# A change to a kernel

A Trainium2 kernel in raw Bass. Each change is traced through the code before it is run; then its result is given, and at the end why.

## The inputs

From the reference program:

~~~python
kernel_name = 'mk_adaln_attn_ffn_d1_seqx_r8_685fd6'
~~~

The reference program's inputs, by name, type and shape:

~~~text
x: float32 [128, 32, 256]
cond_2048: float32 [128, 256]
L0_cond_W_ih: float32 [256, 768]
L0_cond_W_hh: float32 [256, 768]
L0_cond_b_ih: float32 [768]
L0_cond_b_hh: float32 [768]
L0_attn_Wq: float32 [256, 256]
L0_attn_bq: float32 [256]
L0_attn_Wk: float32 [256, 256]
L0_attn_bk: float32 [256]
L0_attn_Wv: float32 [256, 256]
L0_attn_bv: float32 [256]
L0_attn_Wo: float32 [256, 256]
L0_attn_bo: float32 [256]
L0_cond2_coupling: float32 [256, 256]
L0_cond2_bias: float32 [256]
L0_ffn_w_gate: float32 [832, 256]
L0_ffn_w_up: float32 [832, 256]
L0_ffn_w_down: float32 [256, 832]
~~~

## The kernel

This version passes the check below. Parts that the changes do not touch are left out, as marked.

~~~python
from contextlib import ExitStack
import concourse.bass as bass
from concourse import mybir
F32 = mybir.dt.float32
BF16 = mybir.dt.bfloat16
F32R = mybir.dt.float32r
ALU = mybir.AluOpType
ACT = mybir.ActivationFunctionType
X = mybir.AxisListType.X
T = 32
B = 128
NI = 832
NK = 7
DT = 0.01
EPSILON = 0.08
ALPHA = 0.7
BETA = 0.8
CLAMP = 20.0
MAGIC = 12582912.0
TINY = 1e-5
class Engine:
    def __init__(self, name, sem):
        self.name, self.sem, self.count, self.todo, self.seen = name, sem, 0, [], {}
    def __call__(self, make, *waits, inc=True):
        need = []
        for w in waits:
            if w is not None and self.seen.get(id(w[0]), 0) < w[1]:
                self.seen[id(w[0])] = w[1]
                need.append(w)
        if inc:
            self.count += 1
        self.todo.append((make, need, inc))
        return (self.sem, self.count)
    def run(self, eng):
        for make, need, inc in self.todo:
            for sem, value in need:
                eng.wait_ge(sem, value)
            ins = make(eng)
            if inc:
                ins.then_inc(self.sem, 1)
def build(nc, xT, condT, wih, whh, bih, bhh, wq, wk, wv, wo, bqkvo, coupT, cbias, wgT, wuT, wdT, out):
    h = DT
    c = h / 2
    K1 = EPSILON * c
    A = K1 * BETA
    SH = ALPHA / BETA
    with ExitStack() as ctx:
        def sb(name, shape, dt=F32):
            return ctx.enter_context(nc.sbuf_tensor(name, shape, dt))
        def sem(name):
            return ctx.enter_context(nc.semaphore(name))
        PS = ctx.enter_context(nc.psum_tensor("PS", [128, 8, 512], F32))
        x_s = sb("x_s", [128, 2, T * B])
        h_s = sb("h_s", [128, 2, T * B])
        q_s = sb("q_s", [128, 2, T * B])
# ... lines 56 to 59 left out
        wv_s = sb("wv_s", [128, 2, 256])
        part = sb("part", [128, 9216])
# ... lines 62 to 64 left out
        ba = sb("ba", [128, 4, 2])
        cb = sb("cb", [128, 2])
        ident = sb("ident", [128, 128])
# ... lines 68 to 72 left out
        big = sb("big", [128, 8256])
        s_pe, s_act, s_dve, s_pool = sem("s_pe"), sem("s_act"), sem("s_dve"), sem("s_pool")
        PE, AC, DV, PO = (Engine("tensor", s_pe), Engine("scalar", s_act),
                          Engine("vector", s_dve), Engine("gpsimd", s_pool))
        SP = Engine("sync", None)
        dma_sems = []
        def load(dst, src, *waits):
            s = sem(f"ld{len(dma_sems)}")
            dma_sems.append(s)
            SP(lambda e: e.dma_start(dst, src).then_inc(s, 16), *waits, inc=False)
            return (s, 16)
        kp = lambda d: d.rearrange("(k p) n -> p k n", p=128)
        xv = xT.rearrange("(k p) t b -> p k t b", p=128)
        halves = lambda a: a.rearrange("p (k n) -> p k n", k=2)
# ... lines 87 to 90 left out
        l_x = []
        def load_x(n, *waits):
            dst = x_s[:, :, n * 512:(n + 1) * 512].rearrange("p k (t b) -> p k t b", b=B)
            return [load(dst[:, k], xv[:, k, 4 * n:4 * n + 4, :], *waits) for k in range(2)]
        l_x.append(load_x(0))
        l_bi, l_bh = load(bi[:, :], bih), load(bh[:, :], bhh)
        l_whh = load(whh_s, kp(whh))
        l_cond = load(cond[:, :, :], kp(condT))
        l_ba = load(ba[:, :, :], bqkvo)
        l_wqk = [load(wqk_s[:, i], kp(w)) for i, w in enumerate((wq, wk))]
        l_wv = load(wv_s[:, :, :], kp(wv))
# ... lines 102 to 105 left out
        raw = lambda a: a.bitcast(F32R)
        wo_s = halves(wrk[:, 832:1344])
        coup = halves(h_s[:, 0, 832:1344])
# ... lines 109 to 114 left out
        t_id = PO(lambda e: e.affine_select(out=ident[:, :], in_=ident[:, :], compare_op=ALU.not_equal, fill=1.0,
                                            base=0, pattern=[[-1, 128]], channel_multiplier=1), t_i)
# ... lines 117 to 119 left out
        a_o = {}
        def quantise(i, src, dst, free, *loaded):
            t = {}
            def mean():
                t[0] = DV(lambda e: e.tensor_reduce(wsum[:, i:i + 1], src, X, ALU.add, apply_absolute_value=True),
                          *loaded)
                kept.append(keep)
            def keep():
                kept.clear()
                r = PE(lambda e: e.matmul(PS[:, 7, i:i + 1], ones[:, :], wsum[:, i:i + 1], start=True, stop=True),
                       t[0], t_o, a_o["free"])
                a_o["free"] = t[3] = DV(lambda e: e.tensor_scalar(wmean[:, i:i + 1], PS[:, 7, i:i + 1],
                                                                  1.0 / (NI * 256), TINY, ALU.mult, ALU.max), r)
            def scale():
                for f in list(kept):
                    f()
                r = DV(lambda e: e.reciprocal(wscale[:, i:i + 1], wmean[:, i:i + 1]), t[3])
                t[1] = DV(lambda e: e.tensor_scalar(dst, src, wscale[:, i:i + 1], 0.5, ALU.mult, ALU.is_gt), r, free())
            def lower():
                t[2] = DV(lambda e: e.tensor_scalar(src, src, wscale[:, i:i + 1], -0.5, ALU.mult, ALU.is_lt), t[1])
            def difference():
                t_wq[i] = DV(lambda e: e.tensor_tensor(dst, dst, src, ALU.subtract), t[2])
            return [mean, scale, lower, difference]
        t_wq = {}
        kept = []
        gi = big[:, 0:3072].rearrange("p (r m n) -> p r m n", r=2, m=6)
        g_r, g_u, g_az, g_z, g_o, g_zh, g_h0, g_h1 = (
            big[:, 3072 + 256 * i:3328 + 256 * i] for i in range(8))
        wih_hi, wih_lo = (halves(part[:, 1536 * i:1536 * (i + 1)]) for i in range(2))
        wqk_hi, wqk_lo = (part[:, 3072 + 1024 * i:4096 + 1024 * i].rearrange("p (w k n) -> p w k n", w=2, k=2)
                          for i in range(2))
        x_hi, x_lo = ([halves(part[:, at + 512 * r:at + 512 * (r + 1)]) for r in range(2)] for at in (5120, 6144))
        h_hi, h_lo = ([halves(part[:, at + 512 * r:at + 512 * (r + 1)]) for r in range(2)] for at in (7168, 8192))
        bulk_free = [None] * 5
        bulk_n = [0]
        def bulk(passes, n, evacuate, *waits):
            slot = bulk_n[0] % 5
            bulk_n[0] += 1
            p = PS[:, 3 + slot, 0:n]
            for i, (weight, moving) in enumerate(passes):
                t = PE(lambda e, i=i, w=weight, x=moving: e.matmul(p, w, x, start=i == 0, stop=i == len(passes) - 1),
                       bulk_free[slot], *waits, inc=i == len(passes) - 1)
            def later():
                bulk_free[slot] = evacuate(p, t)
                return bulk_free[slot]
            return later, t
        t_gi, t_xs, x_read = {}, {}, {}
        gi_read = [None, None]
        def split_x(n, c0, size, hi_engine, lo_engine):
            xs = x_s[:, :, n * 256 + c0:n * 256 + c0 + size]
            hi, lo = (a[n % 2][:, :, c0:c0 + size] for a in (x_hi, x_lo))
            r = hi_engine(lambda e: e.tensor_copy(raw(hi), xs), *l_x[n // 2], x_read.get(n - 2))
            t_xs[n] = lo_engine(lambda e: e.tensor_tensor(raw(lo), xs, hi, ALU.subtract), r)
        def gi_unit(n, m):
            ms, ns = slice(m * 128, (m + 1) * 128), slice(n * 256, (n + 1) * 256)
            if n == 0:
                passes = [(wih_s[:, k, ms], x_s[:, k, ns]) for k in range(2)]
                waits = [l_wih, *l_x[0]]
            else:
                passes = [(raw(w[:, k, ms]), raw(x[:, k, :])) for k in range(2)
                          for w, x in ((wih_lo, x_hi[n % 2]), (wih_hi, x_lo[n % 2]), (wih_hi, x_hi[n % 2]))]
                waits = [t_wih, t_xs[n]]
            later, x_read[n] = bulk(passes, 256,
                                    lambda p, t: AC(lambda e: e.activation(gi[:, n % 2, m, :], p, ACT.Identity,
                                                                           bias=bg[:, m:m + 1]),
                                                    t, t_bg, gi_read[n % 2]), *waits)
            def evac():
                t_gi[n] = later()
            return evac
        t_h = {}
        h_read = {}
        def qk_unit(j, i):
            w, m = divmod(i, 2)
            ms = slice(m * 128, (m + 1) * 128)
            dst = (q_s, k_s)[w][:, m, :].rearrange("p (b t) -> p t b", t=T)[:, 2 * j:2 * j + 2, :]
            lo, hi = h_lo[j % 2], h_hi[j % 2]
            passes = [(raw(a[:, k, ms]), raw(x[:, k, :])) for k in range(2)
                      for a, x in ((wqk_lo[:, w], hi), (wqk_hi[:, w], lo), (wqk_hi[:, w], hi))]
            later, h_read[j] = bulk(passes, 256,
                                    lambda p, t: DV(lambda e: e.tensor_scalar(
                                        dst, p.rearrange("p (t b) -> p t b", t=2), ba[:, w, m:m + 1], None, ALU.add),
                                        t, l_ba), t_wqk, t_hs[2 * j + 1])
            return later
        t_wh = DV(lambda e: e.tensor_copy(raw(wih_hi), wih_s), l_wih)
        for m in range(6):
            gi_unit(0, m)()
        split_x(1, 0, 256, DV, DV)
        t_wih = DV(lambda e: e.tensor_tensor(raw(wih_lo), wih_s, wih_hi, ALU.subtract), t_wh)
        r = DV(lambda e: e.tensor_copy(raw(wqk_hi), wqk_s), *l_wqk)
        t_wqk = DV(lambda e: e.tensor_tensor(raw(wqk_lo), wqk_s, wqk_hi, ALU.subtract), r)
        t_hs = {}
        hprev = lambda k: cond[:, k, :]
        hfull = cond[:, :, :]
        tk_prev = t_wz = None
        hb = h_s[:, :, :].rearrange("p k (b t) -> p k b t", t=T)
        t_hp = l_cond
        t_ar = t_az = t_u = None
        PR, PN, PZ = PS[:, 0, 0:256], PS[:, 1, 0:256], PS[:, 2, 0:256]
        two = lambda a: a.rearrange("p (m n) -> p m n", m=2)
        t_oz = None
        t_qk = None
        for t in range(T):
# ... lines 222 to 224 left out
            for name, bank, m0, free in (("r", 0, 0, t_ar), ("n", 1, 4, t_u), ("z", 2, 2, t_az)):
                for m in range(2):
                    for k in range(2):
                        tk[name] = PE(lambda e, bank=bank, m=m, m0=m0, k=k, hp=hprev: e.matmul(
                            PS[:, bank, m * 128:(m + 1) * 128], whh_s[:, k, (m0 + m) * 128:(m0 + m + 1) * 128],
                            hp(k), start=k == 0, stop=k == 1), free, t_hp, l_whh, inc=(m, k) == (1, 1))
            if t % 2 == 0:
                todo = [[(gi_unit, n + 1, 3 * i + m) for m in range(3) if n < 15] +
                        [(qk_unit, n - 1, 2 * i + m) for m in range(2) if n > 0] for i in range(2)]
            evacs = [f(*a) for f, *a in todo[t % 2]]
            t_ar = DV(lambda e, g=gis: e.tensor_tensor(two(g_r), two(PR), g[:, 0:2], ALU.add), tk["r"], t_gi[n])
            t_r = AC(lambda e: e.activation(g_r, g_r, ACT.Sigmoid), t_ar)
            t_az = DV(lambda e, g=gis: e.tensor_tensor(two(g_az), two(PZ), g[:, 2:4], ALU.add), tk["z"], t_oz)
            t_z = AC(lambda e: e.activation(g_z, g_az, ACT.Sigmoid), t_az)
            t_oz = AC(lambda e: e.activation(g_o, g_az, ACT.Sigmoid, scale=-1.0), t_az)
            t_zh = PO(lambda e, hf=hfull: e.tensor_tensor(two(g_zh), two(g_z), hf, ALU.mult), t_z, t_hp)
            for m in range(2):
                t_u = DV(lambda e, m=m: e.scalar_tensor_tensor(
                    g_u[:, m * 128:(m + 1) * 128], PN[:, m * 128:(m + 1) * 128], bh[:, 4 + m:5 + m],
                    g_r[:, m * 128:(m + 1) * 128], ALU.add, ALU.mult), t_r, tk["n"])
            t_v = DV(lambda e, g=gis: e.tensor_tensor(two(g_u), two(g_u), g[:, 4:6], ALU.add), t_u)
            gi_read[n % 2] = t_v
            t_n = AC(lambda e: e.activation(g_u, g_u, ACT.Tanh), t_v)
            for f in evacs[:2]:
                t_qk = f()
            evacs = evacs[2:]
            t_a = DV(lambda e: e.tensor_tensor(g_u, g_u, g_o, ALU.mult), t_n, t_oz)
            hnew = two((g_h0, g_h1)[t % 2])
            t_hp = DV(lambda e, hn=hnew: e.tensor_tensor(hn, two(g_u), two(g_zh), ALU.add), t_a, t_zh,
                      t_h.get(t - 2), tk_prev)
            tk_prev = tk["z"]
            t_h[t] = PO(lambda e, hn=hnew, t=t: e.tensor_copy(hb[:, :, :, t], hn), t_hp)
            if evacs:
                t_qk = evacs.pop(0)()
            hi, lo = (a[t // 2 % 2][:, :, t % 2 * B:(t % 2 + 1) * B] for a in (h_hi, h_lo))
            r = AC(lambda e, hn=hnew, hi=hi: e.activation(raw(hi), hn, ACT.Copy), t_hp, h_read.get(t // 2 - 2))
            t_hs[t] = (DV if t == T - 1 else PO)(lambda e, hn=hnew, hi=hi, lo=lo: e.tensor_tensor(raw(lo), hn, hi, ALU.subtract), r)
            hprev = lambda k, hn=hnew: hn[:, k]
            hfull = hnew
            for f in evacs:
                t_qk = f()
            if n < 14:
                split_x(n + 2, t % 2 * B, B, DV, PO)
        for i in range(4):
            t_qk = qk_unit(15, i)()
        l_wo = load(wo_s, kp(wo), tk["z"])
        Vs = [big[:, 1024 * r:1024 * (r + 1)].rearrange("p (g n) -> p g n", g=4) for r in range(2)]
        PT = [big[:, 2048 + 2048 * r:4096 + 2048 * r].rearrange("p (u n) -> p u n", u=16) for r in range(2)]
        Sc, Sm, Ee, Pn = (big[:, 6144 + 512 * i:6656 + 512 * i].rearrange("p (u n) -> p u n", u=16)
                          for i in range(4))
        mx, sm, ri = (big[:, 8192 + 16 * i:8208 + 16 * i] for i in range(3))
        t_old = [t_hp, gi_read[0], gi_read[1], t_oz, t_h[T - 1], t_hs[T - 1], h_read[15]]
        t_zero = [PO(lambda e, r=r: e.memset(PT[r][:, :, :], 0.0), *t_old) for r in range(2)]
        banks = PS[:, 0:4, :].rearrange("p g n -> p (g n)").rearrange("p (u n) -> p u n", u=16)
        feats = PS[:, 5:7, :].rearrange("p g n -> p (g n)").rearrange("p (g k n) -> p g k n", g=4, k=2)
        bc = lambda v: v.rearrange("p (u o) -> p u o", o=1).broadcast_to([128, 16, 32])
        quads = [slice(32 * j, 32 * j + 32) for j in range(4)]
        a_S, a_V, a_Vp, a_sc, a_sm, a_e, a_p, a_PT, a_pv, a_F = ({} for _ in range(10))
        def unit(g, hd):
            return (hd % 2) * 8 + g * 2 + hd // 2
        def a_scores(i):
            for g in range(4):
                for hd in range(4):
                    a, kk, cc, u = 64 * (hd % 2), hd // 2, (4 * i + g) * 128, unit(g, hd)
                    a_S[i] = PE(lambda e, a=a, kk=kk, cc=cc, u=u: e.matmul(
                        PS[:, u // 4, u % 4 * 128:(u % 4 + 1) * 128], q_s[a:a + 64, kk, cc:cc + 128],
                        k_s[a:a + 64, kk, cc:cc + 128], start=True, stop=True),
                        t_qk, t_az, bulk_free[0], a_sc.get(i - 1), inc=hd == 3 and g == 3)
        def a_values(i, hf):
            for g in (2 * hf, 2 * hf + 1):
                for k in range(2):
                    r = PE(lambda e, k=k, g=g: e.matmul(
                        PS[:, 4, (g % 2) * 256:(g % 2) * 256 + 256], h_s[:, k, (4 * i + g) * 128:(4 * i + g + 1) * 128],
                        wv_s[:, k, :], start=k == 0, stop=k == 1), a_V.get("free"), t_h[T - 1], bulk_free[1],
                        l_wv, inc=k == 1)
            a_Vp[i, hf] = r
        def a_keep_values(i, hf):
            a_V["free"] = a_V[i] = AC(lambda e: e.activation(
                Vs[i % 2][:, 2 * hf:2 * hf + 2, :].rearrange("p g n -> p (g n)"), PS[:, 4, :], ACT.Copy),
                a_Vp[i, hf], a_pv.get(i - 2), *t_old)
        def a_keep_scores(i):
            for r in quads:
                a_sc[i] = AC(lambda e, r=r: e.activation(Sc[r], banks[r, :, r], ACT.Copy, scale=0.5),
                             a_S[i], a_sm.get(i - 1), *t_old)
        def a_maximum(i):
            r = DV(lambda e: e.tensor_reduce(mx, Sc, X, ALU.max), a_sc[i], *t_old)
            a_sm[i] = DV(lambda e: e.tensor_tensor(Sm, Sc, bc(mx), ALU.subtract), r, a_e.get(i - 1))
        def a_exp(i):
            a_e[i] = AC(lambda e: e.activation(Ee, Sm, ACT.Exp), a_sm[i], a_p.get(i - 1))
        def a_normal(i):
            r = DV(lambda e: e.tensor_reduce(sm, Ee, X, ALU.add), a_e[i])
            r = DV(lambda e: e.reciprocal(ri, sm), r)
            a_p[i] = DV(lambda e: e.tensor_tensor(Pn, Ee, bc(ri), ALU.mult), r)
        def a_turn(i):
            for r in quads:
                a_PT[i] = DV(lambda e, r=r: e.transpose(PT[i % 2][r, :, r], Pn[r, :, :]), a_p[i], t_zero[i % 2],
                             a_pv.get(i - 2))
        def a_feats(i):
            for g in range(4):
                for hd in range(4):
                    a, off = 64 * (hd % 2), ((g % 2) * 2 + hd // 2) * 128
                    a_pv[i] = PE(lambda e, a=a, g=g, hd=hd, off=off: e.matmul(
                        PS[a:a + 64, 5 + g // 2, off:off + 128], Vs[i % 2][:, g, hd * 64:(hd + 1) * 64],
                        PT[i % 2][:, unit(g, hd), :], start=True, stop=True),
                        a_PT[i], a_V[i], a_F.get(i - 1), bulk_free[2], bulk_free[3], inc=hd == 3 and g == 3)
        def a_keep_feats(i):
            for kk in range(2):
                a_F[i] = AC(lambda e, kk=kk: e.activation(
                    q_s[:, kk, i * 512:(i + 1) * 512].rearrange("p (g n) -> p g n", g=4), feats[:, :, kk, :],
                    ACT.Identity, bias=ba[:, 2, kk:kk + 1]), a_pv[i], a_S[i])
        def a_project(i, m):
            for f in list(kept):
                f()
            for k in range(2):
                r = PE(lambda e, k=k: e.matmul(
                    PS[:, 7, :], wo_s[:, k, m * 128:(m + 1) * 128], q_s[:, k, i * 512:(i + 1) * 512],
                    start=k == 0, stop=k == 1), a_F[i], a_o.get("free"), bulk_free[4], l_wo, inc=k == 1)
            a_o[i, m] = r
        a_add_last = [None]
        def a_add(i, m):
            xd = x_s[:, m, :].rearrange("p (t b) -> p t b", b=B)[:, :, 16 * i:16 * i + 16]
            a_add_last[0] = a_o["free"] = DV(lambda e: e.scalar_tensor_tensor(
                xd, PS[:, 7, :].rearrange("p (b t) -> p t b", t=T), ba[:, 3, m:m + 1], xd,
                ALU.add, ALU.add), a_o[i, m])
        steps = []
        def step():
            if steps:
                steps.pop(0)()
        for i in range(10):
            now, one, two_ = i < 8, 0 <= i - 1 < 8, 0 <= i - 2 < 8
            if now:
                a_scores(i)
                a_values(i, 0)
            if two_:
                a_project(i - 2, 0)
            if now:
                a_keep_scores(i)
                a_keep_values(i, 0)
# ... lines 363 to 374 left out
            if now:
                a_turn(i)
            if one:
                a_feats(i - 1)
                a_keep_feats(i - 1)
            step()
            if i == 3:
                l_coup = load(coup, kp(coupT), a_Vp[3, 1])
                part_of = lambda a: halves(a[:, 0:2 * NI])
                l_w = [load(part_of(stages[0]), kp(wgT), a_S[3]), load(part_of(stages[1]), kp(wuT), a_S[3])]
                wdv = stages[2].rearrange("p (k n) -> p k n", k=NK)
                l_wd = [load(wdv[:, 0:6], wdT[0:768, :].rearrange("(k p) n -> p k n", p=128), a_Vp[3, 1]),
                        load(wdv[0:64, 6], wdT[768:832, :], a_Vp[3, 1])]
                t_wz = DV(lambda e: e.memset(stages[2][64:128, 1536:1792], 0.0), a_Vp[3, 1])
                flat = lambda a: a.rearrange("p k n -> p (k n)")
                steps = (quantise(0, stages[0][:, 0:2 * NI], flat(wg_q), lambda: tk["z"], l_w[0]) +
                         quantise(1, stages[1][:, 0:2 * NI], flat(wu_q), lambda: a_Vp[3, 1], l_w[1]) +
                         quantise(2, stages[2], flat(wd_q), lambda: a_Vp[4, 1], t_wz, *l_wd))
        t_x1 = a_add_last[0]
        while steps:
            step()
        t_cb = DV(lambda e: e.tensor_scalar(cb[:, :], cb[:, :], SH, None, ALU.subtract), l_cb)
        x1_bank, x1_done, t_dd = {}, {}, {}
        def x1_turn(n):
            bank = 2 + n % 4
            for j in range(4):
                r = PE(lambda e, j=j: e.transpose(
                    PS[:, bank, j * 128:(j + 1) * 128], x_s[:, j % 2, (2 * n + j // 2) * B:(2 * n + j // 2 + 1) * B],
                    ident[:, :]), t_x1, x1_bank.get(n % 4), t_id, a_sc[7], a_V[7], a_F[7], inc=j == 3)
            x1_done[n] = r
        def x1_keep(n):
            bank = 2 + n % 4
            dst = x1n[:, 2 * n:2 * n + 2, :].rearrange("p t d -> p (t d)")
            x1_bank[n % 4] = AC(lambda e: e.activation(dst, PS[:, bank, :], ACT.Copy), x1_done[n], a_S[7], t_wq[0], t_wq[1])
        def drive(n):
            for k in range(2):
                t_dd[n] = AC(lambda e, k=k: e.activation(
                    x_s[:, k, n * 512:(n + 1) * 512], x_s[:, k, n * 512:(n + 1) * 512], ACT.Identity,
                    bias=cb[:, k:k + 1]), t_cb, x1_done[2 * n + 1])
        for n in (0, 1):
            x1_turn(n)
        drive(0)
        for n in (0, 1):
            x1_keep(n)
        def PQ(make, *waits):
            return PO(make, *waits, (s_pool, PO.count))
        pos = [0]
        areas = [q_s[:, :, :].rearrange("p k n -> p (k n)"),
                 h_s[:, :, :].rearrange("p k n -> p (k n)")[:, 2240:8192], big[:, :]]
        sizes = [8192, 5952, 8256]
        def take(n):
            if pos[0] + n > sizes[0]:
                areas.pop(0)
                sizes.pop(0)
                pos[0] = 0
            at = pos[0]
            pos[0] += n
            return areas[0][:, at:at + n]
        qn = [take(256) for _ in range(3)]
        pn = [take(256) for _ in range(2)]
        qs = [take(256) for _ in range(3)]
        th = [take(256) for _ in range(2)]
        sq = [take(256) for _ in range(2)]
        w_ = [take(256) for _ in range(2)]
        G = [take(256) for _ in range(2)]
        m1, B1, B2, u3, B3, u4, Z, qu = (take(256) for _ in range(8))
        s1, s3, pa, pz = take(256), take(256), take(256), take(256)
        qf = take(256)
        ob = [take(256) for _ in range(2)]
        sg, hN, hf = take(NI), take(NI), take(NI)
        coups = [take(512).rearrange("p (k n) -> p k n", k=2) for _ in range(3)]
        idents = {}
        for name in ("q2", "Z", "q3"):
            idents[name] = take(128)
        idents["1"] = ident[:, :]
        sm_ = take(32)
        mag = take(2)
        qi = take(128).bitcast(BF16)
        qiT = [take(128).bitcast(BF16).rearrange("p (k n) -> p k n", k=2) for _ in range(2)]
        hq = take(NI // 2).bitcast(BF16)
        hqT = take(NK * 64).bitcast(BF16).rearrange("p (k n) -> p k n", k=NK)
        n2 = 1 - A + A * A
        pc = 1 - (A / 3) * (1 + 2 * (1 - A) + 2 * n2 + (1 - 2 * A * n2))
        qc = (K1 / 3) - (A / 3) * (2 * K1 - 2 * A * K1 + 2 * A * A * K1)
        cA, cB, cC = coups
        t_old = (s_act, AC.count)
        t_mag = DV(lambda e: e.memset(mag, MAGIC), t_old, (s_pe, PE.count))
        for dst, f in ((cA, c), (cB, 2 * c), (cC, c / 3)):
            t_cp = DV(lambda e, dst=dst, f=f: e.tensor_scalar(dst, coup, f, None, ALU.mult), l_coup, t_mag)
        for name, f in (("q2", -2 * c * K1), ("Z", -1 / 3), ("q3", (2 - 2 * c * K1) / 3)):
            t_cp = DV(lambda e, name=name, f=f: e.tensor_scalar(idents[name], ident[:, :], f, None, ALU.mult), t_id)
        condf = cond[:, :, :].rearrange("p k n -> p (k n)")
        t_q = DV(lambda e: e.tensor_copy(qn[2], condf), t_mag)
        t_p_ = DV(lambda e: e.tensor_scalar(pn[1], condf, SH, None, ALU.subtract), t_mag)
        q, p = qn[2], pn[1]
        t_G = PQ(lambda e: e.tensor_tensor(two(G[0]), x_s[:, :, 0:B], two(pn[1]), ALU.subtract), t_p_, t_dd[0])
        L = {}
        F = [{} for _ in range(T)]
        def scales(src, base, w0, n, ready, keep):
            col = lambda i, n=1: sm_[:, base + i:base + i + n]
            t = {}
            def biggest():
                t[0] = DV(lambda e: e.tensor_reduce(col(0), src, X, ALU.max, apply_absolute_value=True), ready())
            def inverse():
                t[1] = DV(lambda e: e.tensor_scalar(col(0), col(0), TINY, 1.0 / 127.0, ALU.max, ALU.mult), t[0])
            def scale():
                t[2] = DV(lambda e: e.reciprocal(col(1), col(0)), t[1])
            def factors():
                t[3] = DV(lambda e: e.tensor_scalar(col(2, n), wmean[:, w0:w0 + n], col(0), None, ALU.mult), t[1])
                keep(t[0], t[2], t[3])
# ... lines 485 to 489 left out
        def f_turn_q(t):
            for k in range(2):
                r = PE(lambda e, k=k: e.transpose(pq[:, k * 128:(k + 1) * 128], qn[t % 3][:, k * 128:(k + 1) * 128],
                                                  ident[:, :]), F[t]["q"], L.get("qf"), L.get("qiT"), inc=k == 1)
            L["b6"] = L["qn", t % 3] = r
        def f_scale_q(t):
            def keep(read, s1, d1):
                F[t]["s1"], F[t]["d1"] = s1, d1
            b6 = L["b6"]
            parts = scales(pq, 4 * (t % 4), 0, 2, lambda: b6, keep)
            def biggest():
                parts[0]()
                L["sc"] = (s_dve, DV.count)
            return [biggest] + parts[1:]
        def f_mult_q(t):
            L["qf"] = F[t]["qf"] = AC(lambda e: e.activation(
                qf, pq, ACT.Identity, scale=sm_[:, 4 * (t % 4) + 1:4 * (t % 4) + 2], bias=mag[:, 0:1]),
                F[t]["s1"], t_mag, L.get("qi"), L["b6"])
        def f_round_q(t):
            L["qi"] = F[t]["qi"] = DV(lambda e: e.tensor_scalar(qi, qf, MAGIC, None, ALU.subtract), F[t]["qf"],
                                      L.get("qiTp"))
        def f_turn_qi(t):
            for k in range(2):
                r = PE(lambda e, k=k: e.transpose(pqi[:, k * 128:(k + 1) * 128], qi[:, k * 128:(k + 1) * 128],
                                                  identb[:, :]), F[t]["qi"], L["qf"], L["sc"], t_idb, inc=k == 1)
            L["b6"] = L["qiTp"] = r
        def f_keep_qi(t):
            L["qiT"] = F[t]["qiT"] = AC(lambda e: e.activation(
                qiT[t % 2], pqi.rearrange("p (k n) -> p k n", k=2), ACT.Copy), L["b6"], L.get("sc"),
                L.get(("up", t % 2)))
        def f_gate(t):
            for s in range(2):
                for k in range(2):
                    r = PE(lambda e, s=s, k=k: e.matmul(pg[:, s], qiT[t % 2][:, k, :],
                                                        wg_q[:, k, s * 416:(s + 1) * 416],
                                                        start=k == 0, stop=k == 1),
                           F[t]["qiT"], L.get("sg"), x1_bank[0], x1_bank[1], inc=(s, k) == (1, 1))
            F[t]["g"] = r
        def f_silu(t):
            L["sg"] = F[t]["sg"] = AC(lambda e: e.activation(
                half(sg), pg, ACT.Silu, scale=sm_[:, 4 * (t % 4) + 2:4 * (t % 4) + 3]), F[t]["g"], F[t]["d1"],
                L.get("hN"))
        def f_up(t):
            for s in range(2):
                for k in range(2):
                    r = PE(lambda e, s=s, k=k: e.matmul(pu[:, s], qiT[t % 2][:, k, :],
                                                        wu_q[:, k, s * 416:(s + 1) * 416],
                                                        start=k == 0, stop=k == 1),
                           F[t]["qiT"], L.get("hN"), x1_bank[2], x1_bank[3], inc=(s, k) == (1, 1))
            F[t]["u"] = L["up", t % 2] = r
        def f_mult_h(t):
            L["hN"] = F[t]["hN"] = DV(lambda e: e.scalar_tensor_tensor(
                half(hN), pu, sm_[:, 4 * (t % 4) + 3:4 * (t % 4) + 4], half(sg), ALU.mult, ALU.mult),
                F[t]["u"], F[t]["sg"], L.get("hf"))
        def f_scale_h(t):
            def keep(read, s2, d2):
                F[t]["s2"], F[t]["d2"] = s2, d2
            return scales(hN, 16 + 4 * (t % 4), 2, 1, lambda: F[t]["hN"], keep)
        def f_mult_hs(t):
            L["hf"] = F[t]["hf"] = AC(lambda e: e.activation(
                hf, hN, ACT.Identity, scale=sm_[:, 17 + 4 * (t % 4):18 + 4 * (t % 4)], bias=mag[:, 0:1]),
                F[t]["s2"], L.get("hq"))
        def f_round_h(t):
            L["hq"] = F[t]["hq"] = AC(lambda e: e.activation(hq, hf, ACT.Copy, bias=-MAGIC), F[t]["hf"],
                                      L.get("hqTp"))
        def f_turn_h(t):
            for k in range(NK):
                n = min(128, NI - k * 128)
                r = PE(lambda e, k=k, n=n: e.transpose(ph[0:n, k * 128:(k + 1) * 128], hq[:, k * 128:k * 128 + n],
                                                       identb[:, :]), F[t]["hq"], L.get("o"), inc=k == NK - 1)
            F[t]["hqTp"] = L["hqTp"] = r
        def f_keep_h(t):
            AC(lambda e: e.activation(hqT[:, 0:6, :], ph[:, 0:768].rearrange("p (k n) -> p k n", k=6), ACT.Copy),
               F[t]["hqTp"], L.get("down"))
            F[t]["hqT"] = AC(lambda e: e.activation(hqT[0:64, 6, :], ph[0:64, 768:896], ACT.Copy))
        def f_down(t):
            for k in range(NK):
                n = min(128, NI - k * 128)
                r = PE(lambda e, k=k, n=n: e.matmul(po, hqT[0:n, k, :], wd_q[0:n, k, :],
                                                    start=k == 0, stop=k == NK - 1), F[t]["hqT"], inc=k == NK - 1)
            F[t]["down"] = L["down"] = r
        def f_out(t):
            o = ob[t % 2]
            L["o"] = DV(lambda e: e.scalar_tensor_tensor(o, po, sm_[:, 18 + 4 * (t % 4):19 + 4 * (t % 4)],
                                                         x1n[:, t, :], ALU.mult, ALU.add),
                        F[t]["down"], F[t]["d2"], L.get(("out", t % 2)))
            SP(lambda e: e.dma_start(out[:, t, :], o).then_inc(s_out[t % 2], 16), L["o"], inc=False)
            L["out", t % 2] = (s_out[t % 2], 16 * (t // 2 + 1))
        s_out = [sem("s_out0"), sem("s_out1")]
        PLAN = {"v": {1: f_scale_q, 4: f_round_q, 10: f_mult_h, 11: f_scale_h, 17: f_out},
                "a": {2: f_mult_q, 6: f_keep_qi, 8: f_silu, 12: f_mult_hs, 13: f_round_h, 15: f_keep_h},
                "p": {0: f_turn_q, 5: f_turn_qi, 7: f_gate, 9: f_up, 14: f_turn_h, 16: f_down}}
        def fillers(engine, slot, among=()):
            mine = []
            for k in sorted(PLAN[engine], reverse=True):
                tile, rest = divmod(slot - k, 4)
                if rest == 0 and 1 <= tile <= T:
                    f = PLAN[engine][k]
                    mine += f(tile - 1) if f in (f_scale_q, f_scale_h) else [lambda f=f, tile=tile: f(tile - 1)]
            among = list(among)
            while mine or among:
                for todo in (among, mine):
                    if todo:
                        todo.pop(0)()
# ... lines 594 to 596 left out
        R = {}
        for t in range(T):
# ... lines 599 to 601 left out
            for s in range(4):
# ... lines 603 to 611 left out
                V = {}
                def stt(name, out, x, f, y, *waits, op=ALU.mult, then=ALU.add):
                    def go():
                        V[name] = DV(lambda e: e.scalar_tensor_tensor(out, x, f, y, op, then),
                                     *[w() if callable(w) else w for w in waits])
                    return go
                sub = 3.0 if s < 3 else 3.0 + 3.0 / c
# ... lines 619 to 624 left out
                elif s == 2:
                    mains = [stt("Z1", Z, u4, -c, q, t_u4, R.get("Z")), cubic,
                             stt("Z", Z, qs[0], -(1 + 2 * c * K1 * A), Z, lambda: V["Z1"])]
                else:
                    def clip_p(px=px):
                        V["p"] = DV(lambda e: e.tensor_scalar(px, pz, CLAMP - SH, -CLAMP - SH, ALU.min, ALU.max),
                                    R["qp", (t - 1) % 3], V["pz"])
                    mains = [stt("pz", pz, qs[2], K1 / 3, pa, t_pa, tq[1]), cubic, clip_p]
                fillers("v", slot, mains)
                if s == 0:
                    bases = [("1", B1, V["B1"])]
                    t_B2 = V["B2"]
                elif s == 1:
                    bases = [("1", B2, t_B2)]
                    t_B3 = V["B3"]
                elif s == 2:
                    bases = [("1", B3, t_B3), ("q2", qs[0], t_q2)]
                    t_Z = V["Z"]
                    R["Z1"] = V["Z1"]
                else:
                    bases = [("Z", Z, t_Z), ("q3", qs[1], t_q3)]
                def add(m, i, n, w, x, *waits):
                    return PE(lambda e: e.matmul(PS[:, m, 0:128], w, x[:, 0:128], start=i == 0, stop=i == n - 1),
                              *waits, ps_read[m] if i == 0 else None, inc=i == n - 1)
                cm = lambda a, m: a[:, m * 128:(m + 1) * 128]
                n = 2 + len(bases)
# ... lines 651 to 684 left out
                if s == 1:
                    t_q3 = nt[1]
                def linear(dst, x, f, y, *waits):
                    r = PQ(lambda e: e.tensor_scalar(s3, x, f, 0.0, ALU.mult, ALU.add), *waits)
                    return r, PQ(lambda e: e.tensor_tensor(dst, s3, y, ALU.add))
                if s == 0:
# ... lines 691 to 718 left out
        for slot in range(4 * T, 4 * T + 18):
            for engine in "vap":
                fillers(engine, slot)
        SP(lambda e: e.wait_ge(s_out[0], 16 * 16), inc=False)
        SP(lambda e: e.wait_ge(s_out[1], 16 * 16), inc=False)
        block = ctx.enter_context(nc.Block())
        for E in (PE, AC, DV, PO, SP):
            def body(eng, E=E):
                E.run(eng)
            {"tensor": block.tensor, "scalar": block.scalar, "vector": block.vector, "gpsimd": block.gpsimd,
             "sync": block.sync}[E.name](body)
def kernel(x, cond_2048, L0_cond_W_ih, L0_cond_W_hh, L0_cond_b_ih, L0_cond_b_hh, L0_attn_Wq, L0_attn_bq,
# ... lines 731 to 736 left out
    def cols(b):
        return np.asarray(b).reshape(-1, 128).T
# ... lines 739 to 751 left out
    args = [nc.dram_tensor(k, v.shape, mb.dt.from_np(v.dtype), kind="ExternalInput").ap() for k, v in arrays.items()]
    out = nc.dram_tensor("out", (128, 32, 256), mb.dt.float32, kind="ExternalOutput").ap()
# ... lines 754 to 757 left out
~~~

## The check

Each version is built for the chip and then run in the instruction-level simulator with its race detector on. The run must end, and the outputs must be finite and agree with the reference within bounds. A version can fail by a data race, a semaphore race, a deadlock, NaN or inf, wrong values, a read of memory that it has not written, or a refusal by the build. The simulator fills memory that was never written with NaN and refuses most reads of bytes that still belong to an earlier tile. The race detector takes semaphore waits and drains, with what follows from them, as order. Queue order serves between TensorE's matmuls and transposes, except in the row-tile case below; on another engine it does not order a compute instruction's write after an earlier compute instruction's read, whatever the distance. It also counts as data races, when nothing orders them, two engines on one PSUM bank and 32-partition quadrant, reads included; two matmuls from different row tiles of one tiling mode into one bank and quadrant; and two Pool instructions in which different Q7 cores both read or both write the same 16 partitions, the cores being counted from each operand's start partition. A wait on an engine's compute instruction covers its earlier compute instructions. Most reads of SBUF or PSUM bytes last written under another tensor's name are refused, padding included.

## Change 1, to the kernel above

~~~diff
--- before.py
+++ after.py
@@ -138,7 +138,7 @@
             def lower():
                 t[2] = DV(lambda e: e.tensor_scalar(src, src, wscale[:, i:i + 1], -0.5, ALU.mult, ALU.is_lt), t[1])
             def difference():
-                t_wq[i] = DV(lambda e: e.tensor_tensor(dst, dst, src, ALU.subtract), t[2])
+                t_wq[i] = PO(lambda e: e.tensor_tensor(dst, dst, src, ALU.subtract), t[2])
             return [mean, scale, lower, difference]
         t_wq = {}
         kept = []
@@ -198,7 +198,7 @@
             later, h_read[j] = bulk(passes, 256,
                                     lambda p, t: DV(lambda e: e.tensor_scalar(
                                         dst, p.rearrange("p (t b) -> p t b", t=2), ba[:, w, m:m + 1], None, ALU.add),
-                                        t, l_ba), t_wqk, t_hs[2 * j + 1])
+                                        t, l_ba), t_wqk, t_hs[2 * j], t_hs[2 * j + 1])
             return later
         t_wh = DV(lambda e: e.tensor_copy(raw(wih_hi), wih_s), l_wih)
         for m in range(6):
@@ -234,40 +234,51 @@
             evacs = [f(*a) for f, *a in todo[t % 2]]
             t_ar = DV(lambda e, g=gis: e.tensor_tensor(two(g_r), two(PR), g[:, 0:2], ALU.add), tk["r"], t_gi[n])
             t_r = AC(lambda e: e.activation(g_r, g_r, ACT.Sigmoid), t_ar)
-            t_az = DV(lambda e, g=gis: e.tensor_tensor(two(g_az), two(PZ), g[:, 2:4], ALU.add), tk["z"], t_oz)
-            t_z = AC(lambda e: e.activation(g_z, g_az, ACT.Sigmoid), t_az)
-            t_oz = AC(lambda e: e.activation(g_o, g_az, ACT.Sigmoid, scale=-1.0), t_az)
-            t_zh = PO(lambda e, hf=hfull: e.tensor_tensor(two(g_zh), two(g_z), hf, ALU.mult), t_z, t_hp)
             for m in range(2):
                 t_u = DV(lambda e, m=m: e.scalar_tensor_tensor(
                     g_u[:, m * 128:(m + 1) * 128], PN[:, m * 128:(m + 1) * 128], bh[:, 4 + m:5 + m],
                     g_r[:, m * 128:(m + 1) * 128], ALU.add, ALU.mult), t_r, tk["n"])
             t_v = DV(lambda e, g=gis: e.tensor_tensor(two(g_u), two(g_u), g[:, 4:6], ALU.add), t_u)
-            gi_read[n % 2] = t_v
             t_n = AC(lambda e: e.activation(g_u, g_u, ACT.Tanh), t_v)
+            t_az = DV(lambda e, g=gis: e.tensor_tensor(two(g_az), two(PZ), g[:, 2:4], ALU.add), tk["z"], t_oz)
+            gi_read[n % 2] = t_az
+            t_z = AC(lambda e: e.activation(g_z, g_az, ACT.Sigmoid), t_az)
+            t_oz = AC(lambda e: e.activation(g_o, g_az, ACT.Sigmoid, scale=-1.0), t_az)
+            t_zh = DV(lambda e, hf=hfull: e.tensor_tensor(two(g_zh), two(g_z), hf, ALU.mult), t_z, t_hp)
             for f in evacs[:2]:
                 t_qk = f()
             evacs = evacs[2:]
             t_a = DV(lambda e: e.tensor_tensor(g_u, g_u, g_o, ALU.mult), t_n, t_oz)
             hnew = two((g_h0, g_h1)[t % 2])
             t_hp = DV(lambda e, hn=hnew: e.tensor_tensor(hn, two(g_u), two(g_zh), ALU.add), t_a, t_zh,
-                      t_h.get(t - 2), tk_prev)
+                      t_h.get(t - 2), t_hs.get(t - 2), tk_prev)
             tk_prev = tk["z"]
             t_h[t] = PO(lambda e, hn=hnew, t=t: e.tensor_copy(hb[:, :, :, t], hn), t_hp)
             if evacs:
                 t_qk = evacs.pop(0)()
             hi, lo = (a[t // 2 % 2][:, :, t % 2 * B:(t % 2 + 1) * B] for a in (h_hi, h_lo))
             r = AC(lambda e, hn=hnew, hi=hi: e.activation(raw(hi), hn, ACT.Copy), t_hp, h_read.get(t // 2 - 2))
-            t_hs[t] = (DV if t == T - 1 else PO)(lambda e, hn=hnew, hi=hi, lo=lo: e.tensor_tensor(raw(lo), hn, hi, ALU.subtract), r)
+            t_hs[t] = (DV if t == T - 1 else PO)(
+                lambda e, hn=hnew, hi=hi, lo=lo: e.tensor_tensor(raw(lo), hn, hi, ALU.subtract), r)
             hprev = lambda k, hn=hnew: hn[:, k]
             hfull = hnew
             for f in evacs:
                 t_qk = f()
             if n < 14:
                 split_x(n + 2, t % 2 * B, B, DV, PO)
+        def split(hi, lo, src, *waits):
+            r = DV(lambda e: e.tensor_copy(raw(hi), src), *waits)
+            return DV(lambda e: e.tensor_tensor(raw(lo), src, hi, ALU.subtract), r)
+        cut = lambda at, n: halves(part[:, at:at + n])
+        v_hi, v_lo = ([cut(at, 1024), cut(at + 2048, 1024)] for at in (0, 1024))
+        wv_hi, wv_lo, wo_hi, wo_lo = cut(5120, 512), cut(5632, 512), cut(8192, 512), cut(8704, 512)
+        f_hi, f_lo = cut(6144, 1024), cut(7168, 1024)
+        l_wo = load(wo_s, kp(wo), tk["z"])
         for i in range(4):
             t_qk = qk_unit(15, i)()
-        l_wo = load(wo_s, kp(wo), tk["z"])
+        t_wv = split(wv_hi, wv_lo, wv_s[:, :, :], l_wv, x_read[15])
+        a_hs = {0: split(v_hi[0], v_lo[0], h_s[:, :, 0:512], t_h[T - 1], x_read[15])}
+        t_wo = split(wo_hi, wo_lo, wo_s, l_wo, h_read[15])
         Vs = [big[:, 1024 * r:1024 * (r + 1)].rearrange("p (g n) -> p g n", g=4) for r in range(2)]
         PT = [big[:, 2048 + 2048 * r:4096 + 2048 * r].rearrange("p (u n) -> p u n", u=16) for r in range(2)]
         Sc, Sm, Ee, Pn = (big[:, 6144 + 512 * i:6656 + 512 * i].rearrange("p (u n) -> p u n", u=16)
@@ -290,13 +301,19 @@
                         PS[:, u // 4, u % 4 * 128:(u % 4 + 1) * 128], q_s[a:a + 64, kk, cc:cc + 128],
                         k_s[a:a + 64, kk, cc:cc + 128], start=True, stop=True),
                         t_qk, t_az, bulk_free[0], a_sc.get(i - 1), inc=hd == 3 and g == 3)
+        def a_split(i):
+            src, hi, lo = h_s[:, :, i * 512:(i + 1) * 512], v_hi[i % 2], v_lo[i % 2]
+            r = PO(lambda e: e.tensor_copy(raw(hi), src), t_h[T - 1], h_read[15], a_Vp.get((i - 2, 1)))
+            a_hs[i] = PO(lambda e: e.tensor_tensor(raw(lo), src, hi, ALU.subtract), r)
         def a_values(i, hf):
+            hi, lo = v_hi[i % 2], v_lo[i % 2]
             for g in (2 * hf, 2 * hf + 1):
-                for k in range(2):
-                    r = PE(lambda e, k=k, g=g: e.matmul(
-                        PS[:, 4, (g % 2) * 256:(g % 2) * 256 + 256], h_s[:, k, (4 * i + g) * 128:(4 * i + g + 1) * 128],
-                        wv_s[:, k, :], start=k == 0, stop=k == 1), a_V.get("free"), t_h[T - 1], bulk_free[1],
-                        l_wv, inc=k == 1)
+                passes = [(x[:, k, g * 128:(g + 1) * 128], w[:, k, :]) for k in range(2)
+                          for x, w in ((lo, wv_hi), (hi, wv_lo), (hi, wv_hi))]
+                for n, (x, w) in enumerate(passes):
+                    r = PE(lambda e, n=n, g=g, x=x, w=w: e.matmul(
+                        PS[:, 4, (g % 2) * 256:(g % 2) * 256 + 256], raw(x), raw(w), start=n == 0, stop=n == 5),
+                        a_V.get("free"), bulk_free[1], t_wv, a_hs[i], inc=n == 5)
             a_Vp[i, hf] = r
         def a_keep_values(i, hf):
             a_V["free"] = a_V[i] = AC(lambda e: e.activation(
@@ -328,17 +345,24 @@
                         PT[i % 2][:, unit(g, hd), :], start=True, stop=True),
                         a_PT[i], a_V[i], a_F.get(i - 1), bulk_free[2], bulk_free[3], inc=hd == 3 and g == 3)
         def a_keep_feats(i):
+            four = lambda a, kk: a[:, kk, :].rearrange("p (g n) -> p g n", g=4)
             for kk in range(2):
-                a_F[i] = AC(lambda e, kk=kk: e.activation(
-                    q_s[:, kk, i * 512:(i + 1) * 512].rearrange("p (g n) -> p g n", g=4), feats[:, :, kk, :],
-                    ACT.Identity, bias=ba[:, 2, kk:kk + 1]), a_pv[i], a_S[i])
+                r = AC(lambda e, kk=kk: e.activation(raw(four(f_hi, kk)), feats[:, :, kk, :], ACT.Identity,
+                                                     bias=ba[:, 2, kk:kk + 1]),
+                       a_pv[i], a_o.get((i - 1, 1)), h_read[15], x_read[15])
+            for kk in range(2):
+                a_F[i] = DV(lambda e, kk=kk: e.scalar_tensor_tensor(
+                    raw(four(f_lo, kk)), feats[:, :, kk, :], ba[:, 2, kk:kk + 1], four(f_hi, kk),
+                    ALU.add, ALU.subtract), r)
         def a_project(i, m):
             for f in list(kept):
                 f()
-            for k in range(2):
-                r = PE(lambda e, k=k: e.matmul(
-                    PS[:, 7, :], wo_s[:, k, m * 128:(m + 1) * 128], q_s[:, k, i * 512:(i + 1) * 512],
-                    start=k == 0, stop=k == 1), a_F[i], a_o.get("free"), bulk_free[4], l_wo, inc=k == 1)
+            ms = slice(m * 128, (m + 1) * 128)
+            passes = [(w[:, k, ms], x[:, k, :]) for k in range(2)
+                      for w, x in ((wo_lo, f_hi), (wo_hi, f_lo), (wo_hi, f_hi))]
+            for n, (w, x) in enumerate(passes):
+                r = PE(lambda e, n=n, w=w, x=x: e.matmul(PS[:, 7, :], raw(w), raw(x), start=n == 0, stop=n == 5),
+                       a_F[i], a_o.get("free"), bulk_free[4], t_wo, inc=n == 5)
             a_o[i, m] = r
         a_add_last = [None]
         def a_add(i, m):
@@ -346,6 +370,25 @@
             a_add_last[0] = a_o["free"] = DV(lambda e: e.scalar_tensor_tensor(
                 xd, PS[:, 7, :].rearrange("p (b t) -> p t b", t=T), ba[:, 3, m:m + 1], xd,
                 ALU.add, ALU.add), a_o[i, m])
+        pos = [0]
+        h_all = h_s[:, :, :].rearrange("p k n -> p (k n)")
+        areas = [h_all[:, 2240:4096], h_all[:, 5888:8192], q_s[:, :, :].rearrange("p k n -> p (k n)"), big[:, :]]
+        def take(n):
+            if pos[0] + n > areas[0].shape[1]:
+                areas.pop(0)
+                pos[0] = 0
+            at = pos[0]
+            pos[0] += n
+            return areas[0][:, at:at + n]
+        coups = [take(512).rearrange("p (k n) -> p k n", k=2) for _ in range(3)]
+        idents = {}
+        for name in ("q2", "Z", "q3"):
+            idents[name] = take(128)
+        idents["1"] = ident[:, :]
+        n2 = 1 - A + A * A
+        pc = 1 - (A / 3) * (1 + 2 * (1 - A) + 2 * n2 + (1 - 2 * A * n2))
+        qc = (K1 / 3) - (A / 3) * (2 * K1 - 2 * A * K1 + 2 * A * A * K1)
+        cA, cB, cC = coups
         steps = []
         def step():
             if steps:
@@ -353,6 +396,8 @@
         for i in range(10):
             now, one, two_ = i < 8, 0 <= i - 1 < 8, 0 <= i - 2 < 8
             if now:
+                if i < 7:
+                    a_split(i + 1)
                 a_scores(i)
                 a_values(i, 0)
             if two_:
@@ -378,6 +423,11 @@
                 a_feats(i - 1)
                 a_keep_feats(i - 1)
             step()
+            if i == 8:
+                for dst, f in ((cA, c), (cB, 2 * c), (cC, c / 3)):
+                    t_cp = PO(lambda e, dst=dst, f=f: e.tensor_scalar(dst, coup, f, 0.0, ALU.mult, ALU.add), l_coup, a_Vp[7, 1])
+                for name, f in (("q2", -2 * c * K1), ("Z", -1 / 3), ("q3", (2 - 2 * c * K1) / 3)):
+                    t_cp = PO(lambda e, name=name, f=f: e.tensor_scalar(idents[name], ident[:, :], f, 0.0, ALU.mult, ALU.add), t_id)
             if i == 3:
                 l_coup = load(coup, kp(coupT), a_Vp[3, 1])
                 part_of = lambda a: halves(a[:, 0:2 * NI])
@@ -391,8 +441,7 @@
                          quantise(1, stages[1][:, 0:2 * NI], flat(wu_q), lambda: a_Vp[3, 1], l_w[1]) +
                          quantise(2, stages[2], flat(wd_q), lambda: a_Vp[4, 1], t_wz, *l_wd))
         t_x1 = a_add_last[0]
-        while steps:
-            step()
+        t_qs = a_S[7]
         t_cb = DV(lambda e: e.tensor_scalar(cb[:, :], cb[:, :], SH, None, ALU.subtract), l_cb)
         x1_bank, x1_done, t_dd = {}, {}, {}
         def x1_turn(n):
@@ -418,18 +467,6 @@
             x1_keep(n)
         def PQ(make, *waits):
             return PO(make, *waits, (s_pool, PO.count))
-        pos = [0]
-        areas = [q_s[:, :, :].rearrange("p k n -> p (k n)"),
-                 h_s[:, :, :].rearrange("p k n -> p (k n)")[:, 2240:8192], big[:, :]]
-        sizes = [8192, 5952, 8256]
-        def take(n):
-            if pos[0] + n > sizes[0]:
-                areas.pop(0)
-                sizes.pop(0)
-                pos[0] = 0
-            at = pos[0]
-            pos[0] += n
-            return areas[0][:, at:at + n]
         qn = [take(256) for _ in range(3)]
         pn = [take(256) for _ in range(2)]
         qs = [take(256) for _ in range(3)]
@@ -442,27 +479,13 @@
         qf = take(256)
         ob = [take(256) for _ in range(2)]
         sg, hN, hf = take(NI), take(NI), take(NI)
-        coups = [take(512).rearrange("p (k n) -> p k n", k=2) for _ in range(3)]
-        idents = {}
-        for name in ("q2", "Z", "q3"):
-            idents[name] = take(128)
-        idents["1"] = ident[:, :]
         sm_ = take(32)
         mag = take(2)
         qi = take(128).bitcast(BF16)
         qiT = [take(128).bitcast(BF16).rearrange("p (k n) -> p k n", k=2) for _ in range(2)]
         hq = take(NI // 2).bitcast(BF16)
         hqT = take(NK * 64).bitcast(BF16).rearrange("p (k n) -> p k n", k=NK)
-        n2 = 1 - A + A * A
-        pc = 1 - (A / 3) * (1 + 2 * (1 - A) + 2 * n2 + (1 - 2 * A * n2))
-        qc = (K1 / 3) - (A / 3) * (2 * K1 - 2 * A * K1 + 2 * A * A * K1)
-        cA, cB, cC = coups
-        t_old = (s_act, AC.count)
-        t_mag = DV(lambda e: e.memset(mag, MAGIC), t_old, (s_pe, PE.count))
-        for dst, f in ((cA, c), (cB, 2 * c), (cC, c / 3)):
-            t_cp = DV(lambda e, dst=dst, f=f: e.tensor_scalar(dst, coup, f, None, ALU.mult), l_coup, t_mag)
-        for name, f in (("q2", -2 * c * K1), ("Z", -1 / 3), ("q3", (2 - 2 * c * K1) / 3)):
-            t_cp = DV(lambda e, name=name, f=f: e.tensor_scalar(idents[name], ident[:, :], f, None, ALU.mult), t_id)
+        t_mag = DV(lambda e: e.memset(mag, MAGIC), a_pv[7], a_F[7], a_Vp[7, 1], t_qs)
         condf = cond[:, :, :].rearrange("p k n -> p (k n)")
         t_q = DV(lambda e: e.tensor_copy(qn[2], condf), t_mag)
         t_p_ = DV(lambda e: e.tensor_scalar(pn[1], condf, SH, None, ALU.subtract), t_mag)
@@ -523,7 +546,7 @@
                     r = PE(lambda e, s=s, k=k: e.matmul(pg[:, s], qiT[t % 2][:, k, :],
                                                         wg_q[:, k, s * 416:(s + 1) * 416],
                                                         start=k == 0, stop=k == 1),
-                           F[t]["qiT"], L.get("sg"), x1_bank[0], x1_bank[1], inc=(s, k) == (1, 1))
+                           F[t]["qiT"], L.get("sg"), x1_bank[0], x1_bank[1], t_wq[0], inc=(s, k) == (1, 1))
             F[t]["g"] = r
         def f_silu(t):
             L["sg"] = F[t]["sg"] = AC(lambda e: e.activation(
@@ -535,7 +558,7 @@
                     r = PE(lambda e, s=s, k=k: e.matmul(pu[:, s], qiT[t % 2][:, k, :],
                                                         wu_q[:, k, s * 416:(s + 1) * 416],
                                                         start=k == 0, stop=k == 1),
-                           F[t]["qiT"], L.get("hN"), x1_bank[2], x1_bank[3], inc=(s, k) == (1, 1))
+                           F[t]["qiT"], L.get("hN"), x1_bank[2], x1_bank[3], t_wq[1], inc=(s, k) == (1, 1))
             F[t]["u"] = L["up", t % 2] = r
         def f_mult_h(t):
             L["hN"] = F[t]["hN"] = DV(lambda e: e.scalar_tensor_tensor(
@@ -566,7 +589,7 @@
             for k in range(NK):
                 n = min(128, NI - k * 128)
                 r = PE(lambda e, k=k, n=n: e.matmul(po, hqT[0:n, k, :], wd_q[0:n, k, :],
-                                                    start=k == 0, stop=k == NK - 1), F[t]["hqT"], inc=k == NK - 1)
+                                                    start=k == 0, stop=k == NK - 1), F[t]["hqT"], t_wq[2], inc=k == NK - 1)
             F[t]["down"] = L["down"] = r
         def f_out(t):
             o = ob[t % 2]
@@ -631,6 +654,8 @@
                                     R["qp", (t - 1) % 3], V["pz"])
                     mains = [stt("pz", pz, qs[2], K1 / 3, pa, t_pa, tq[1]), cubic, clip_p]
                 fillers("v", slot, mains)
+                if slot > 0:
+                    step()
                 if s == 0:
                     bases = [("1", B1, V["B1"])]
                     t_B2 = V["B2"]
~~~

### Trace

1. Hunks in order.
- `difference` moves from DV to PO (`t_wq[i]`).
- `qk_unit` adds a wait on `t_hs[2 * j]`.
- Recurrence: the z gate moves after the n gate, `t_zh` moves to DV, `gi_read` becomes `t_az`, and `t_hp` adds `t_hs.get(t - 2)`.
- `split` and cuts of `part` appear, and `l_wo` is issued earlier.
- `a_split`, `a_values`, `a_keep_feats` and `a_project` become three-pass F32R (banks 4, 5, 6, 7).
- `take`, coups and idents move before attention, written by PO at i == 8.
- `while steps` goes, and `step()` enters the solver loop.
- `t_mag` waits change. `f_gate`, `f_up` and `f_down` add `t_wq` waits.

2. Recurrence, g buffers. Is `g_zh` overwritten under its reader? The writer `t_zh` and the reader `t_hp` are both DV, where queue order does not serve. `t_zh` names a wait on the previous `t_hp`, which `t_v`'s wait on `t_u`, a higher s_dve count, already covers. At t=0 that wait is `l_cond`, which covers the read of cond. `g_z`: AC `t_z` waits on `t_az`, a DV count above the old `t_zh`. `g_o`: `t_oz` waits on the same `t_az`, above the old `t_a`. `g_u`: `t_u` waits on `t_r`, which waits on `t_ar`, which waits on `tk["r"]`, which waits on the old `t_hp`. `g_az`: `t_az` waits on the old `t_oz`, which covers `t_z`.

3. Is `gi_read = t_az` too early? `t_az` is now issued after `t_v` on DV, so a wait on it covers the reads of columns 0:2, 4:6 and 2:4. Banks 0, 1 and 2 are freed by `t_ar`, `t_u` and `t_az`, each the last reader. `a_scores` waits on `t_az` and `t_qk`, both DV, and `t_qk` is later than all three.

4. `hnew` at t=2 rewrites `g_h0`. Its readers are PO copy `t_h[0]`, AC hi (waited on by `t_hs[0]`), PO lo `t_hs[0]`, PE at t=1 (`tk_prev`), and DV `t_zh` at t=1 (covered by the DV waits on `t_a` and `t_zh`). All are waited on. At t=31, `t_hs` is DV while `t_hs[30]` is PO; `qk_unit(15, ...)` now names both.

5. Cuts of `part`. `v_hi[0]`, `v_lo[0]` take 0:2048 and `v_hi[1]` takes 2048:3072, all old wih; `v_lo[1]` takes 3072:4096, old `wqk_hi`. `wv_*` takes 5120:6144 (`x_hi`), `f_hi` 6144:7168 (`x_lo`), `f_lo` 7168:8192 (`h_hi`), `wo_*` 8192:9216 (`h_lo`). The DV split of chunk 0 and wv waits on `x_read[15]`, the last gi matmul. `a_split(1)` waits on `h_read[15]`, later on PE, which also covers wqk. `t_wo` waits on `h_read[15]`, taken after `qk_unit(15, 3)`. `f_hi` waits on both. `f_lo` on DV waits on `r`, the AC write that followed those waits. `l_wo` waits on the last `tk["z"]`, the last reader of whh.

6. `a_split` slots. `a_split(2)` reuses slot 0 with `a_Vp[0, 1]`, which waited on `a_hs[0]`. `a_split(7)`, issued at i=6, waits on `a_Vp[5, 1]`. Hi to lo inside a split carries `r`. `h_s` readers are now PO and DV. The overwriters wait on `a_Vp[3, 1]` or `a_Vp[4, 1]`, which waited on `a_hs[3]` or `a_hs[4]` and so cover the splits. Operands of the F32R matmuls are all written through `raw(...)`, and all are in SBUF for PO.

7. Does `a_keep_feats` make AC and DV meet on banks 5 and 6? DV waits on `r`, the second AC read, which covers the first. The next `a_feats` waits on `a_F`, now DV. Rewriting `f_hi` waits on `a_o[(i-1, 1)]`. Its issue sits in left-out lines; they stand before this call in the iteration, and all projections precede a later use. For chunk 0 the get returns None, with nothing to protect. The DV operation has one PSUM tensor input, which is legal. `x1_turn` waits on `a_F[7]`, covering both readers.

8. Allocation. Area 1 is 4096-2240 = 1856 columns: coups 1536, two idents to 1792; the third would reach 1920, so it opens area 2 at 5888. Area 2 is 2304: ident 128, qn to 896, pn to 1408, qs to 2176, th moves on. In q_s: th, sq, `w_`, G to 2048, eight tiles to 4096, four to 5120, qf 5376, ob 5888, sg 6720, hN 7552; hf would reach 8384 and moves to big. Big uses 832+32+2+128+256+416+448 = 2114 of 8256. All fit.

9. PO writes of coups at i == 8 wait on `l_coup` and `a_Vp[7, 1]`, which waited on `a_hs[7]`; every split read of `h_s` is done. The third ident follows under the same PO wait, and `t_id` covers its source. The consumers' waits are partly left out; `t_G` is a later PO instruction, so a solver matmul that waits on G covers them, and `t_cp` keeps its name.

10. `t_mag` drops the full AC and PE counts. Big 0:2114 holds Vs and the start of PT[0]: last readers `a_pv[7]`. q_s: last reader is `a_S[7]`, because features no longer go there. h_s: `a_Vp[7, 1]`. `t_q` and `t_p_` wait on `t_mag`, and `t_G` on `t_p_`. AC work still pending (`x1_keep`, `drive`) touches `x1n` and `x_s`, not these areas. The later AC `qf` waits on `t_mag`.

11. Deferred steps. Twelve are made at i == 3; the printed `step()` gives six for i=4..9, and others may be in left-out lines. `x1_keep(0)` looks up `t_wq[1]`, needing eight; that rests on left-out lines. The leftovers drain one per slot from slot 1. `f_gate(0)` is issued at slot 11, `f_down(0)` at slot 20, so `t_wq[2]` exists by then. The bank 7 matmul of `keep` waits on `a_o["free"]`; the names `ph` and `po` are first used at slots 18 and 20, after it. Instructions are appended in one global order and wait only backwards, so no cycle forms.

12. `difference` on PO waits on `t[2]`, covering DV's `dst` and `src` writes. All operands start at partition 0, so the Q7 cores keep their own partitions. `f_gate`, `f_up` and `f_down` wait on it, and `x1_keep` waits before overwriting.

13. Weighing. No printed access is left open. The remaining doubt is the number of left-out `step()` calls and left-out users of `t_old`. The riskiest new access is the PO write of the coups over `h_s`, closed by `a_Vp[7, 1]` through `a_hs[7]`; next is the reuse of big and q_s, closed by the four waits of `t_mag`. The three-pass products keep near-fp32 precision. The forecast is a pass.

Verdict before the run: it passes the check (chance of passing: 84 in 100).

### Result

The version passed the check.

## Why change 1 passed

A near version failed with a data race:

~~~text
PsumBankConflict: PSUM bank conflict (core 0): DVE READ(PS) and the earlier Activation READ(PS) both use PSUM bank 5, partitions 0-31, and nothing orders them: the earlier instruction is Activation instruction #272 and engine DVE is only synchronized with Activation instructions through #271.
Prior Instruction I-5166 : ACT Activation out=[dt.float32r@part_set+6656:[[9216, 128], [1, 512]]] in=[dt.float32@PS_set+2688:[[4096, 128], [256, 4], [1, 128]], dt.float32@ba_set+5:[[8, 128], [1, 1]], 1, 0] func=ActivationFunctionType.Identity  update:S[s_act]++1
[cut]
~~~

From that version to this one (the hunks that bear on the fault; 11 others are left out):

~~~diff
--- before.py
+++ after.py
@@ -346,11 +346,13 @@
                         a_PT[i], a_V[i], a_F.get(i - 1), bulk_free[2], bulk_free[3], inc=hd == 3 and g == 3)
         def a_keep_feats(i):
+            four = lambda a, kk: a[:, kk, :].rearrange("p (g n) -> p g n", g=4)
             for kk in range(2):
-                four = lambda a, kk=kk: a[:, kk, :].rearrange("p (g n) -> p g n", g=4)
-                r = AC(lambda e, kk=kk, d=four(f_hi): e.activation(raw(d), feats[:, :, kk, :], ACT.Identity,
-                                                                   bias=ba[:, 2, kk:kk + 1]),
+                r = AC(lambda e, kk=kk: e.activation(raw(four(f_hi, kk)), feats[:, :, kk, :], ACT.Identity,
+                                                     bias=ba[:, 2, kk:kk + 1]),
                        a_pv[i], a_o.get((i - 1, 1)), h_read[15], x_read[15])
-                a_F[i] = DV(lambda e, kk=kk, hi=four(f_hi), lo=four(f_lo): e.scalar_tensor_tensor(
-                    raw(lo), feats[:, :, kk, :], ba[:, 2, kk:kk + 1], hi, ALU.add, ALU.subtract), r)
+            for kk in range(2):
+                a_F[i] = DV(lambda e, kk=kk: e.scalar_tensor_tensor(
+                    raw(four(f_lo, kk)), feats[:, :, kk, :], ba[:, 2, kk:kk + 1], four(f_hi, kk),
+                    ALU.add, ALU.subtract), r)
         def a_project(i, m):
             for f in list(kept):
~~~

The easiest place to break is `a_keep_feats`. ScalarE and VectorE now both read `feats`, banks 5 and 6, on all partitions. The rule comes from the check and from the Trainium skill's PSUM page: two engines on one bank and quadrant must be ordered, read against read included.

The passing version issues both ScalarE reads in one loop and the VectorE reads in a second. Both VectorE reads wait on `r`, which is then the kk=1 activation, and its count covers kk=0. The next chunk's activations wait on `a_pv[i]`, whose matmuls waited on `a_F.get(i - 1)`, the last VectorE read.

The near version had one loop. VectorE kk=0 waited only on the kk=0 activation, while the kk=1 activation, next in ScalarE's queue, did not wait for that VectorE read. The message fits: `PS_set+2688` is 5*512+128, the kk=1 half starting in bank 5. Activation #272 is that read, and VectorE was synchronized only through #271, kk=0. The VectorE instruction is not printed; it is likely the kk=0 `scalar_tensor_tensor`.

On a chip. No chip run of this version is shown, and a pass in the simulator leaves that open.

The trace in hindsight. The forecast was right. Step 7 decided it: "DV waits on `r`, the second AC read, which covers the first".

Step 6 is false in "The overwriters wait on `a_Vp[3, 1]` or `a_Vp[4, 1]`": the coups, written into `h_s`, wait on `a_Vp[7, 1]`, and so do the `h_s` tiles behind `t_mag`. Steps 9 and 10 have that right. The layout, the sums 1856, 2304, 8384 and 2114, the twelve steps and slots 11, 18 and 20 recount correctly.

Step 9 guessed at the consumers' waits. Step 11 rested on left-out `step()` calls. Step 13's precision claim had no support printed. The pass settles these for the simulator: `t_wq[1]` existed in time, the consumers were ordered and the values lay within bounds.

To carry over. When a PSUM evacuation is split between ScalarE and VectorE in a loop, check that each VectorE read and each ScalarE access to the same bank and quadrant are ordered: either the VectorE read waits on the last ScalarE access, not only on the one producing its operand, or the ScalarE access that follows waits on that VectorE read; disjoint columns and read-only access do not excuse it.
